# A change to a kernel

A Trainium2 kernel in raw Bass. Each change is traced through the code before it is run; then its result is given, and at the end why.

## The inputs

From the reference program:

~~~python
kernel_name = 'mk_adaln_d1_jaxref_r4_a2eb44'
~~~

The reference program's inputs, by name, type and shape:

~~~text
L0_attn_x: float32 [8, 1024, 256]
L0_attn_wq: float32 [256, 256]
L0_attn_aq: float32 [16, 256]
L0_attn_bq: float32 [256, 16]
L0_attn_wk: float32 [256, 256]
L0_attn_ak: float32 [16, 256]
L0_attn_bk: float32 [256, 16]
L0_attn_wv: float32 [256, 256]
L0_attn_av: float32 [16, 256]
L0_attn_bv: float32 [256, 16]
L0_attn_wo: float32 [256, 256]
L0_attn_ao: float32 [16, 256]
L0_attn_bo: float32 [256, 16]
L0_ffn_Wg: float32 [4, 256]
L0_ffn_bg: float32 [4]
L0_ffn_Wi: float32 [1024, 256]
L0_ffn_Wo: float32 [256, 1024]
L0_ffn_A: float32 [4, 4, 256]
L0_ffn_B: float32 [4, 1024, 4]
L0_c: float32 [8, 256]
L0_wmod: float32 [256, 1536]
~~~

## The kernel

This version passes the check below. Parts that the changes do not touch are left out, as marked.

~~~python
from contextlib import ExitStack
# ... lines 2 to 7 stand in the diff
ACT = mybir.ActivationFunctionType
AX = mybir.AxisListType
P = 128
DH = 16
HG = 4
# ... lines 13 to 15 left out
KS = SPLIT * DH
# ... lines 17 to 27 left out
UNITS = attention_units()
NU = len(UNITS)
GROUPS = 4
MAX_BANKS = 3
# ... lines 32 to 53 left out
def pe_cost(step):
    if step[0] == "mx":
# ... lines 56 to 62 stand in the diff
    steps = max_steps()
    if 0 < k < LATE_MAXIMA or first_batch and g == 0 and k < LATE_MAXIMA:
# ... lines 65 to 71 left out
def opened(name, *a):
    steps = [(name, *a)]
    while steps[-1][0] in GOES_ON:
        steps.append((GOES_ON[steps[-1][0]], *a))
    return steps + [("vs", *a)] * (name == "va")
# ... lines 77 to 96 stand in the diff
        spare = [opened(*p) for p in pj[len(PJ_UNITS):]] * pre
        dense = ffn
# ... lines 99 to 105 stand in the diff
                slots[u] += opened(*p)
            for i, u in enumerate(V_UNITS):
                slots[u] += opened("va", i)
        else:
            for i in range(STAT_PARTS):
# ... lines 111 to 135 stand in the diff
        c, kt = UNITS[k]
        mx = unit_maxima(u, pre and not post, lead)
        following = []
        if u + 1 < GROUPS * NU or lead:
            following = score_steps((u + 1) // NU % 2, *UNITS[(u + 1) % NU])
        if k in HALF_READ and (pre or g < 2):
# ... lines 142 to 147 stand in the diff
            held = [together.pop()]
        begun = len([s for s in together if s[0] in ("fb", "fa")])
# ... lines 150 to 153 left out
        beside = chains[u]
# ... lines 155 to 161 left out
            if s[0] == "mx" and s[2:] == max_steps()[-1]:
# ... lines 163 to 168 left out
    at = {s: i for i, s in enumerate(plan)}
    if pre:
# ... lines 171 to 189 stand in the diff
def chain_steps(names):
    parts = {"ls": STAT_PARTS, "ln": NORM_PARTS, "ro": ROUTE_PARTS}
    return [(n, i) for n in names for i in range(parts[n[:2]])]
# ... lines 193 to 214 stand in the diff
            plan += [(name, half, ft + i) for i in range(2) for name in ("fa", "fx")]
            plan += [("fb", half, ft + i) for i in range(2)]
        plan += [s for t in range(4) for s in opened("wa", half, t)]
# ... lines 218 to 223 stand in the diff
        names.append(f"bank{bank}")
    if step[0] in DENSE and step[0] not in GOES_ON or step[0] in CLOSES:
# ... lines 226 to 254 left out
        bank = None
# ... lines 256 to 259 left out
        elif s in open_at:
# ... lines 261 to 269 left out
def walk(eng, batches, run, late=None, passes=(), until=None):
    counts = {}
    bank_next = [0]
    def phase(plan, it):
        steps, bank_next[0] = with_banks(plan, bank_next[0])
        held_back = []
        for s, bank in steps:
            def done(name, now=dict(counts)):
                return now.get(name, 0)
# ... lines 279 to 286 left out
            for n in tallied(s, bank):
# ... lines 288 to 294 stand in the diff
    phase(body_plan(pre=True, post=False, lead=True, ahead=True), 0)
    for it in range(1, batches - 1):
        phase(body_plan(pre=True, post=True, lead=True, ahead=it + 2 < batches), it)
    phase(body_plan(pre=False, post=True, lead=False, ahead=False), batches - 1)
    phase(epilogue_plan(), batches)
# ... lines 300 to 305 stand in the diff
    F = Wi.shape[0]
    E, RK, _ = A.shape
    T = S // P
    KC = D // P
    FT = F // P
    HB = S // 2
# ... lines 312 to 315 left out
    out_t = out.rearrange("b (t p) d -> b t p d", p=P)
# ... lines 317 to 329 stand in the diff
        bg_b = sb("bg_b", [P, E])
        prio = sb("prio", [P, T, E])
        mod_t = sb("mod_t", [P, NB, 8])
# ... lines 333 to 352 stand in the diff
        ratio_b = sb("ratio_b", [P, 2, HB])
        low_st = sb("low_st", [P, 2, S], BF16)
# ... lines 355 to 364 left out
        nt = sb("nt", [P, 4, T])
# ... lines 366 to 371 left out
        x2n = hid[:, :, :].rearrange("p a b -> p (a b)")[:, 0:T * D].rearrange("p (t d) -> p t d", t=T)
        hid_f = hid[:, :, :].rearrange("p a b -> p (a b)")
        wi_raw = hid_f[:, 0:FT * D].rearrange("p (t d) -> p t d", t=FT)
        wo_raw = hid_f[:, FT * D:2 * FT * D].rearrange("p (t f) -> p t f", t=KC)
# ... lines 376 to 398 stand in the diff
        dense = ctx.enter_context(nc.psum_tensor("dense", [P, 2, HB], F32))
# ... lines 400 to 410 left out
        v_d = nc.dram_tensor("values_scratch", [2, S, D], F32, kind="Internal").ap()
# ... lines 412 to 421 left out
        gates_out = sem("gates_out")
# ... lines 423 to 427 left out
        norm1_ready = sem("norm1_ready")
        norm2_ready = sem("norm2_ready")
        norm_chain = sem("norm_chain")
        dense_full = sem("dense_full")
# ... lines 432 to 437 stand in the diff
        part3_ready = sem("part3_ready")
        rows_chain = sem("rows_chain")
        ROW_LINKS = 2 * ROW_QUERIES + 2
        blank_out = sem("blank_out")
        stack_in = [[sem(f"stack_in{s}{half}") for half in range(2)] for s in range(2)]
        parts_out = [sem(f"parts_out{i}") for i in range(2)]
# ... lines 444 to 453 left out
        v_out = [sem(f"v_out{i}") for i in range(2)]
        vg_in = [sem(f"vg_in{i}") for i in range(2)]
        pv_done = sem("pv_done")
        ov_free = sem("ov_free")
# ... lines 458 to 467 left out
        WNAMES = "qkvo"
        NORM_LINKS = 2 * T + 1 + 2 + 3 * 3 + 1
# ... lines 470 to 473 left out
        def _(sp):
# ... lines 475 to 493 left out
            def run(step, done, it, bank):
                kind, *a = step
                db, db_b = dense_bank(bank)
                if kind == "xin":
                    after(sp, dense_full, done("full"))
                    sp.dma_start(xin[:, :, :], x_t[(done("xin") + 1) % NB]).then_inc(xin_in, 16)
                elif kind == "xl":
# ... lines 501 to 509 stand in the diff
                elif kind == "ps":
                    ot, later = a
                    sp.wait_ge(part3_ready, done("pj") - later)
                    for s in range(2):
# ... lines 514 to 520 stand in the diff
                    after(sp, scores_ready, done("qk"))
                    sp.wait_ge(parts_out[ot], done(f"ps{ot}") * (2 * 16))
                    rows = slice(lower * HG * DH, (lower + 1) * HG * DH)
                    cols = slice(half * HB, (half + 1) * HB)
                    sp.wait_ge(blank_out, 16)
# ... lines 526 to 533 left out
                elif kind == "vs":
                    i = a[0]
# ... lines 536 to 542 stand in the diff
                    for i in range(2):
                        sp.wait_ge(v_out[i], 16 * done(f"vs{i}"))
                    sp.wait_ge(consts_ready, 7)
                    rows = v_d[done("vg") // GROUPS % 2].rearrange("(t p) d -> p t d", p=P)
                    for j in range(HG):
                        head = slice((HG * g + j) * DH, (HG * g + j + 1) * DH)
                        sp.dma_start(v_g[:, g % 2, :, j, 0:DH], rows[:, :, head]).then_inc(vg_in[g % 2], 16)
# ... lines 550 to 561 left out
        def _(pool):
# ... lines 563 to 601 left out
            def run(step, done, it, bank):
                kind, *a = step
                if kind == "qk":
                    slot, ch, kt, h0, heads = a
                    if kt // 4 == ch and h0 + heads == HG:
                        par = UNITS.index((ch, kt)) % 2
                        pool.wait_ge(exp_done, done("qk") + 1)
                        after(pool, fenced, done("qk diagonal"))
                        nc.gpsimd.tensor_tensor(fence[:, 0:1], fence[:, 1:2], fence[:, 2:3],
                                                ALU.mult).then_inc(fenced, 1)
                        tri = probs[:, par, :, 0:P]
                        nc.gpsimd.affine_select(
                            out=tri, in_=tri, compare_op=ALU.is_ge, fill=0.0, base=0,
# ... lines 615 to 625 stand in the diff
                    nc.gpsimd.tensor_tensor(hid[:, ft, :], hid[:, ft, :], second[:, ft % 2, :],
                                            ALU.add).then_inc(hid_ready, 1)
                elif kind == "op":
                    i = a[0]
                    half = i // 2
                    pool.wait_ge(x1_in[half], 16 * done(f"xl{half}"))
                    pool.wait_ge(dense_free[bank], done(f"bank{bank}"))
# ... lines 633 to 642 left out
        def _(pe):
            def setup(i, db, db_b):
# ... lines 645 to 692 left out
                elif i == 17:
                    pe.wait_ge(expert_in, 16 * (1 + E))
                    for k in range(KC):
                        last = nc.tensor.transpose(db[:, k * 32:(k + 1) * 32], r_raw[0:32, k * P:(k + 1) * P],
                                                   ident[0:32, 0:32])
                elif i == 18:
                    pe.wait_ge(setup_chain, 17)
                    for t in range(FT):
# ... lines 701 to 719 stand in the diff
                return last
            def run(step, done, it, bank):
                kind, *a = step
                db, db_b = dense_bank(bank)
# ... lines 724 to 756 left out
                elif kind == "pv":
# ... lines 758 to 760 left out
                    if kt == 0:
                        after(pe, ov_free, done("ov"))
                        pe.wait_ge(vg_in[slot], HG * 16 * done(f"vg{slot}"))
                    pe.wait_ge(exp_done, done("scored") + len(score_steps(slot, ch, kt)))
                    if kt // 4 == ch:
                        pe.wait_ge(masked, done("pv diagonal") + 1)
                    for j in range(HG):
                        last = nc.tensor.matmul(ov[32 * j:32 * j + 32, HB - n:HB], v_g[:, slot, kt, j, :],
                                                probs[:, par, j, 0:n],
# ... lines 770 to 778 stand in the diff
                    nc.tensor.matmul(db[:, :], b_stack[0:KS, ft * P:(ft + 1) * P],
                                     low_st[0:KS, 0, half * HB:(half + 1) * HB], start=False,
                                     stop=True).then_inc(base_full, 1)
                elif kind == "fb":
                    half, ft = a
                    pe.wait_ge(relu_done, done("fb") + 1)
# ... lines 785 to 787 left out
                elif kind == "w":
                    half, t = a
                    for ft in range(FT // 2, FT):
                        if t == 0 and ft in (FT // 2, FT - 2):
                            pe.wait_ge(hid_ready, done("fb") - (2 if ft < FT - 2 else 0))
                        last = nc.tensor.matmul(db[:, 0:D], hid[:, ft, t * P:(t + 1) * P], wo_t[:, ft, :],
                                                start=False, stop=(ft == FT - 1))
                    last.then_inc(dense_full, 1)
                elif kind in DENSE:
                    if needs_all(step):
                        evacuated(pe, done)
                    else:
                        after(pe, dense_free[bank], done(f"bank{bank}"))
# ... lines 801 to 811 stand in the diff
                        k, half = divmod(a[0], 2)
# ... lines 813 to 819 stand in the diff
                    elif kind == "mt":
                        pe.wait_ge(route_ready, done("routed"))
                        for t in range(T):
                            last = nc.tensor.transpose(db_b[0:KS, t * P:(t + 1) * P],
                                                       low_w[:, a[0], t].rearrange("p s n -> p (s n)"), ident_b[:, :])
                    elif kind == "nm":
                        pe.wait_ge(negm_split, done("ms"))
                        for t in range(T):
# ... lines 828 to 837 stand in the diff
                            for j in range(4):
                                last = nc.tensor.matmul(db[32 * j:32 * j + 32, 0:D], rout_t[:, k, :],
                                                        c_t[:, k, j * D:(j + 1) * D],
                                                        start=(k == 0), stop=(k == KC - 1))
                    elif kind == "rx":
                        for s in range(2):
# ... lines 844 to 849 stand in the diff
                        half, t = a
                        for ft in range(FT // 2):
                            if (t, ft) == (0, 0):
                                pe.wait_ge(hid_ready, done("fb") - FT // 2)
# ... lines 854 to 859 left out
        def _(act):
            def setup(i, db, db_b, done):
                if i == 0:
                    act.wait_ge(cond_in, 16)
                    nc.scalar.activation(c_sig[0:NB, :], c_raw[0:NB, :], ACT.Exp, scale=-1.0).then_inc(cond_exp, 1)
                act.wait_ge(dense_full, done("full") + 1)
                if i == 0:
                    return nc.scalar.copy(cond_t, db[:, 0:KC * NB].rearrange("p (k b) -> p k b", k=KC))
                if i == 1:
                    return nc.scalar.copy(mod_t[:, :, :].rearrange("p b n -> p n b"),
                                          db[:, 0:8 * NB].rearrange("p (n b) -> p n b", b=NB))
                if i == 2:
                    return nc.scalar.copy(gate_raw[0:NB, :], db[0:NB, :])
                if i <= 4:
# ... lines 874 to 880 stand in the diff
                if i <= 16:
                    return nc.scalar.copy(wo_t[:, 2 * (i - 13):2 * (i - 13) + 2, :],
                                          db[:, :].rearrange("p (k d) -> p k d", k=2))
                if i == 17:
                    return nc.scalar.copy(rout_t[:, :, :], db[:, 0:KC * 32].rearrange("p (k n) -> p k n", k=KC))
                if i == 18:
                    return nc.scalar.copy(b_stack[0:KS, :], db_b[0:KS, :])
            def run(step, done, it, bank):
                kind, *a = step
                db, db_b = dense_bank(bank)
                if kind == "qk":
# ... lines 892 to 896 left out
                    act.wait_ge(scores_ready, done("qk") + 1)
                    nc.scalar.activation(probs[:, par, h0:h0 + heads, 0:n],
                                         st[:, score_bank(ch, kt, h0), 0:heads * n].rearrange("p (j q) -> p j q", q=n),
                                         ACT.Exp, scale=SCORE_SCALE).then_inc(exp_done, 1)
# ... lines 901 to 907 stand in the diff
                        act.wait_ge(route_diff, done("routed") + 1)
                        nc.scalar.activation(rv[:, 1], rv[:, 0], ACT.Exp).then_inc(route_exp, 1)
                    return
                if kind == "su":
                    if a[0] == 1:
                        act.wait_ge(rows_chain, ROW_LINKS)
                        for i, stack in enumerate((q_st, k_st)):
# ... lines 915 to 921 stand in the diff
                    return
                if kind not in ("t1", "t2", "pj", "vp", "ct", "rt", "mt", "rb", "fx", "nm"):
# ... lines 924 to 949 stand in the diff
                    nc.scalar.copy(c_t[:, k, half * HB:(half + 1) * HB], db[:, :]).then_inc(dense_free[bank], 1)
                elif kind == "rt":
                    nc.scalar.copy(rout_sb[:, :], db[:, 0:D]).then_inc(dense_free[bank], 1)
                elif kind == "mt":
                    nc.scalar.copy(low_st[0:KS, a[0], :], db_b[0:KS, :]).then_inc(dense_free[bank], 1)
                elif kind == "rb":
                    nc.scalar.copy(ratio_b[:, a[0], :], db[:, :]).then_inc(dense_free[bank], 1)
# ... lines 957 to 960 left out
        def _(dve):
# ... lines 962 to 1030 left out
            def route(n, i):
# ... lines 1032 to 1079 left out
                else:
# ... lines 1081 to 1089 left out
                    nc.vector.tensor_tensor(stack[:, :, 5, :], left, stack[:, :, 2, :],
                                            ALU.subtract).then_inc(route_ready, 1)
                assert k[0] == (5, 9, 14, 15, 18, ROUTE_LINKS)[i], k[0]
            def run(step, done, it, bank):
# ... lines 1094 to 1099 stand in the diff
                        setup_gates()
                        dve.wait_ge(consts_ready, 7)
                    elif a[0] == N_PROJECTION_SETUP:
                        setup_expert()
                elif kind == "ls1":
                    if a[0] == 0:
                        dve.wait_ge(xin_in, 16 * (done("ls1 all") + 1))
                    norm_stats(xin, a[0])
                elif kind in ("ln1", "ln2"):
                    if a[0] == 0:
# ... lines 1110 to 1113 left out
                        else:
# ... lines 1115 to 1126 stand in the diff
                elif kind == "ro":
                    if a[0] == 0:
# ... lines 1129 to 1142 left out
                elif kind == "ms":
                    dve.wait_ge(max_free, done("mx"))
                    nc.vector.tensor_tensor(negm[:, 4:T, :], negm[:, 4:T, :], negm_left[:, :, :],
                                            ALU.min).then_inc(negm_ready, 1)
                    dve.wait_ge(negm_ready, done("ms") + 1)
                    nc.vector.tensor_copy(m_w[:, :, :, 0], negm[:, :, :]).then_inc(negm_hi, 1)
                    dve.wait_ge(negm_hi, done("ms") + 1)
                    nc.vector.tensor_tensor(m_w[:, :, :, 1], negm[:, :, :], m_w[:, :, :, 0],
# ... lines 1151 to 1157 stand in the diff
                    nc.vector.tensor_tensor(rest[:, par, :], db[:, :], dst[:, 0, :],
                                            ALU.subtract).then_inc(dense_free[bank], 1)
                    dve.wait_ge(dense_free[bank], done(f"bank{bank}"))
                    nc.vector.tensor_copy(dst[:, 1, :], rest[:, par, :]).then_inc(part2_ready, 1)
                elif kind == "ce":
                    g, ch = a
# ... lines 1164 to 1211 left out
def kernel(**inputs):
# ... lines 1213 to 1217 left out
    for name in _INS:
        a = np.ascontiguousarray(inputs[name])
        arrays[f"in_{name}"] = a
        args.append(nc.dram_tensor(f"in_{name}", a.shape, mybir.dt.from_np(a.dtype), kind="ExternalInput").ap())
    x = inputs["L0_attn_x"]
    args.append(nc.dram_tensor("out_x", x.shape, F32, kind="ExternalOutput").ap())
# ... lines 1224 to 1226 left out
~~~

## The check

Each version is built for the chip and then run in the instruction-level simulator with its race detector on. The run must end, and the outputs must be finite and agree with the reference within bounds. A version can fail by a data race, a semaphore race, a deadlock, NaN or inf, wrong values, a read of memory that it has not written, or a refusal by the build. The simulator fills memory that was never written with NaN and refuses most reads of bytes that still belong to an earlier tile. The race detector takes semaphore waits and drains, with what follows from them, as order. Queue order serves between TensorE's matmuls and transposes, except in the row-tile case below; on another engine it does not order a compute instruction's write after an earlier compute instruction's read, whatever the distance. It also counts as data races, when nothing orders them, two engines on one PSUM bank and 32-partition quadrant, reads included; two matmuls from different row tiles of one tiling mode into one bank and quadrant; and two Pool instructions in which different Q7 cores both read or both write the same 16 partitions, the cores being counted from each operand's start partition. A wait on an engine's compute instruction covers its earlier compute instructions. Most reads of SBUF or PSUM bytes last written under another tensor's name are refused, padding included.

## Change 1, to the kernel above

~~~diff
--- before.py
+++ after.py
@@ -2,6 +2,7 @@
 import concourse.bass as bass
 from concourse import mybir
 F32 = mybir.dt.float32
+F32R = mybir.dt.float32r
 BF16 = mybir.dt.bfloat16
 I32 = mybir.dt.int32
 ALU = mybir.AluOpType
@@ -56,7 +57,7 @@
         _, _, _, heads, qt, chunk = step
         return max_keys(qt, chunk) * heads / 2.4
     return {"ct": 520, "oa": 875, "op": 875, "t1": 520, "t2": 520, "rt": 1000, "rx": 200, "mt": 500, "rb": 300,
-            "pa": 875, "pj": 875, "va": 875, "vp": 875, "fa": 875, "fx": 1095, "fb": 220, "wa": 875, "w": 875,
+            "pa": 640, "pj": 640, "va": 680, "vp": 680, "fa": 640, "fx": 860, "fb": 220, "wa": 875, "w": 875,
             "ce": 500, "nm": 600}.get(step[0], 0)
 def unit_maxima(u, first_batch, lead):
     g, k = divmod(u, NU)
@@ -77,20 +78,30 @@
 def body_plan(pre, post, lead, ahead):
     slots = {u: [] for u in range(GROUPS * NU)}
     chains = {u: [] for u in range(GROUPS * NU)}
+    begins = {u: [] for u in range(GROUPS * NU)}
     pj = [("pa", w, ot, half) for ot in range(2) for half in range(2) for w in "qk"]
     extra = {}
     if post:
         slots[1] += [("ct", i) for i in range(4)]
         for i in range(4):
             slots[2 + i] += opened("oa", i)
-            chains[4 + i].append(("ls2", i))
-        for i, u in enumerate((7, 8, 8, 8, 9, 9, 9)):
+            chains[5 + i].append(("ls2", i))
+        for i, u in enumerate((9, 9, 9, 10, 10, 11, 11)):
             chains[u].append(("ln2", i))
-        slots[10] += [("t2", i) for i in range(4)]
-        slots[11] += [("rt",), ("rx",)]
-        for i, u in enumerate((12, 12, 13, 13, 14, 14)):
+        slots[12] += [("t2", i) for i in range(4)]
+        if pre:
+            for half in range(2):
+                chains[half].append(("hs", half))
+            for i in range(4):
+                begins[3 + i].append(("hl", i))
+        for i in range(4):
+            begins[14 + i].append(("ch", i))
+            begins[16 + i].append(("cs", i))
+        slots[13] += [("rt",), ("rx",)]
+        for i, u in enumerate((14, 15, 16, 17, 18, 19)):
             chains[u].append(("ro", i))
-        slots[16] += [("mt", v) for v in range(2)] + [("rb", half) for half in range(2)]
+        for i, p in enumerate((("mt", 0), ("mt", 1), ("rb", 0), ("rb", 1))):
+            slots[21 + i].append(p)
         ffn = []
         for half in range(2):
             ffn += [opened("fa", half, ft) for ft in range(8)] + [opened("wa", half, t) for t in range(4)]
@@ -99,7 +110,7 @@
         for at, q in zip(PJ_SLOTS, spare):
             dense = dense[:at] + [q] + dense[at:]
         for i, q in enumerate(dense):
-            slots[17 + 30 * i // len(dense)] += q
+            slots[21 + 26 * i // len(dense)] += q
     if pre:
         if post:
             for u, p in zip(PJ_UNITS, pj):
@@ -111,25 +122,27 @@
                 chains[i // 2].append(("ls1", i))
             for i in range(NORM_PARTS):
                 chains[2 + i // 4].append(("ln1", i))
-            slots[4] += [("t1", i) for i in range(4)] + [("xin",)]
+            slots[4] += [("t1", i) for i in range(4)]
+            chains[5] += [("hs", half) for half in range(2)]
+            for i in range(4):
+                begins[6 + i].append(("hl", i))
             for i, p in enumerate(pj):
-                slots[5 + 2 * i] += opened(*p)
+                slots[8 + 2 * i if i < 4 else 23 + i] += opened(*p)
             for i in range(4):
-                slots[6 + 2 * i] += opened("va", i)
+                slots[10 + i] += opened("va", i)
         extra[PS_UNITS[0]] = ("ps", 0, 0)
         extra[PS_UNITS[1]] = ("ps", 1, 0)
-    if ahead and post:
-        extra[3] = ("xin",)
     if ahead:
+        extra[31] = ("xin",)
         for i in range(STAT_PARTS):
-            chains[39 + i // 2].append(("ls1", i))
+            chains[35 + i].append(("ls1", i))
         for i in range(NORM_PARTS):
-            chains[41 + i // 2].append(("ln1", i))
+            chains[42 + i // 2].append(("ln1", i))
         slots[46] += [("t1", i) for i in range(4)]
     plan = []
     if post:
         plan.append(("xl", 1))
-    extra[34] = ("xl", 0)
+    extra[37] = ("xl", 0)
     held = []
     for u in range(GROUPS * NU):
         g, k = divmod(u, NU)
@@ -142,6 +155,7 @@
             plan.append(("rs", g % 2, HALF_READ.index(k), (g + 2) % GROUPS))
         if u in extra:
             plan.append(extra[u])
+        plan += begins[u]
         together = held + slots[u]
         held = []
         if together and together[-1][0] == "fb" and u + 1 < GROUPS * NU:
@@ -171,19 +185,21 @@
         assert at["vp", 3] < at["vg", 0]
         assert at["rs", 1, 1, GROUPS - 1] < at["ps", 1, 0] < at["rs", 1, 0, 1]
         assert at["pj", "k", 0, 1] < at["ps", 0, 0] < at["rs", 0, 0, 0] and at["pj", "k", 1, 1] < at["ps", 1, 0]
+        assert at["ps", 0, 0] < at["pa", "q", 1, 0]
     if ahead:
         assert at["vp", 3] < at["t1", 0] and at["ln1", NORM_PARTS - 1] < at["t1", 0]
+        assert at["vp", 3] < at["xin",] and at["pj", "k", 1, 1] < at["xin",]
     if post:
         assert at["op", 3] < at["ls2", 3] and at["ln2", NORM_PARTS - 1] < at["t2", 0]
         assert at["rx",] < at["ro", 0] and at["ro", ROUTE_PARTS - 1] < at["mt", 0]
     return plan
-POOL_IDLE = frozenset("mx pv qk nm ce ov vg ms rs t1 t2 ls1 ls2 ln1 ln2 ro ct rt rx".split())
+POOL_IDLE = frozenset("mx pv qk nm ce ov vg ms rs t1 t2 ls1 ls2 ln1 ro ct rt rx hs".split())
 LATE_MAXIMA = 9
 SHORT_STEPS = 10
-PJ_UNITS = (0, 6, 10, 11, 15)
-PJ_SLOTS = (5, 9, 13)
-V_UNITS = (7, 8, 12, 13)
-PS_UNITS = (17, 36)
+PJ_UNITS = ()
+PJ_SLOTS = (0, 1, 2, 3, 9, 10, 11, 12)
+V_UNITS = (10, 15, 19, 20)
+PS_UNITS = (25, 38)
 STAT_PARTS = 4
 NORM_PARTS = 7
 ROUTE_PARTS = 6
@@ -193,22 +209,23 @@
 def prologue_plan():
     pj = [[s for half in range(2) for w in "qk" for s in opened("pa", w, ot, half)] for ot in range(2)]
     plan = [("su", i) for i in range(N_PROJECTION_SETUP)]
-    plan += chain_steps(("ls1", "ln1")) + [("t1", i) for i in range(4)] + [("xin",)]
+    plan += chain_steps(("ls1", "ln1")) + [("t1", i) for i in range(4)]
+    plan += [s for half in range(2) for s in (("hs", half), ("hl", 2 * half), ("hl", 2 * half + 1))] + [("xin",)]
     values = [opened("va", i) for i in range(4)]
     plan += values[0] + values[1] + pj[0] + [("ps", 0, 0)]
     plan += values[2] + values[3] + [("rs", g, half, g) for g in range(2) for half in range(2)] + [("vg", 0)]
-    plan += pj[1][:6] + [("su", N_PROJECTION_SETUP)]
-    beside = [pj[1][6:]] + [[("su", i)] for i in range(N_PROJECTION_SETUP + 1, N_SETUP)]
+    plan += [("su", i) for i in range(N_PROJECTION_SETUP, N_SETUP)]
     mx = [("mx", 0, *s) for s in max_steps()]
-    for i, s in enumerate(beside):
-        plan += s + mx[4 * i:4 * i + 4]
-    assert 4 * len(beside) >= len(mx)
+    tiles = len(pj[1]) // 2
+    for i in range(tiles):
+        plan += mx[len(mx) * i // tiles:len(mx) * (i + 1) // tiles] + pj[1][2 * i:2 * i + 2]
     plan += [("ms",), ("ps", 1, 0), ("nm", 0)] + score_steps(0, *UNITS[0])
     return plan
 def epilogue_plan():
     plan = [("xl", 1), ("ce", GROUPS - 1, 1)] + [("ct", i) for i in range(4)]
     plan += [s for i in range(4) for s in opened("oa", i)]
-    plan += chain_steps(("ls2", "ln2")) + [("t2", i) for i in range(4)] + [("rt",), ("rx",)] + chain_steps(("ro",))
+    plan += chain_steps(("ls2", "ln2")) + [("t2", i) for i in range(4)] + [("rt",), ("rx",)]
+    plan += [("ch", i) for i in range(4)] + [("cs", i) for i in range(4)] + chain_steps(("ro",))
     plan += [("mt", v) for v in range(2)] + [("rb", half) for half in range(2)]
     for half in range(2):
         for ft in range(0, 8, 2):
@@ -218,6 +235,7 @@
     return plan
 N_PROJECTION_SETUP = 9
 N_SETUP = 19
+SPLIT_SETUP = (5, 6, 7, 9, 10, 11, 12)
 def tallied(step, bank):
     names = [step[0]]
     if step[0] in DENSE:
@@ -288,7 +306,9 @@
                 counts[n] = counts.get(n, 0) + 1
             if s[0] in ("mt", "rb"):
                 counts["turned"] = counts["full"]
-            if s[0] in ("vp", "rx"):
+            if s[0] == "rt":
+                counts["rt full"] = counts["full"]
+            if s[0] in ("vp", "rx", "t1", "t2"):
                 counts[f"{s[0]} bank{bank}"] = counts[f"bank{bank}"]
         assert not held_back
     phase(prologue_plan(), -1)
@@ -300,6 +320,8 @@
 def after(eng, sem, value):
     if value > 0:
         eng.wait_ge(sem, value)
+def of_half(count, half):
+    return (count - 1) // 4 * 4 + 2 * half + 2
 def adaln_block(nc, x, wq, aq, bq, wk, ak, bk, wv, av, bv, wo, ao, bo, Wg, bg, Wi, Wo, A, Bm, c, wmod, out):
     NB, S, D = x.shape
     R = aq.shape[0]
@@ -317,13 +339,20 @@
     with ExitStack() as ctx:
         def sb(name, shape, dt=F32):
             return ctx.enter_context(nc.sbuf_tensor(name, shape, dt))
+        def shared(name, shape, rounded, rounded_shape):
+            with nc.sbuf_tensor(name, shape, F32) as whole:
+                at = whole
+            return at, sb(rounded, rounded_shape, F32R)
         def sem(name):
             return ctx.enter_context(nc.semaphore(name))
         ident = sb("ident", [P, P])
         ident_b = sb("ident_b", [P, P], BF16)
         causal_rows = sb("causal_rows", [P, 2, P], BF16)
-        w_t = sb("w_t", [P, 4, KC, D])
-        wi_t = sb("wi_t", [P, KC, F])
+        w_hi = sb("w_hi", [P, 3, KC, D], F32R)
+        w_out = sb("w_out", [P, KC, D])
+        w_lo = sb("w_lo", [P, 3, KC, D], F32R)
+        wi_t = sb("wi_t", [P, KC, F], F32R)
+        wi_lo = sb("wi_lo", [P, KC, F], F32R)
         wo_t = sb("wo_t", [P, FT, D])
         rout_t = sb("rout_t", [P, KC, 32])
         b_stack = sb("b_stack", [P, F], BF16)
@@ -333,20 +362,20 @@
         mod1 = sb("mod1", [P, 4])
         mod2 = sb("mod2", [P, 4])
         gates_b = sb("gates_b", [P, 2 * D])
-        xin = sb("xin", [P, T, D])
+        xin, xin_r = shared("xin", [P, T, D], "xin_r", [P, T * D])
         x1 = sb("x1", [P, T, D])
-        h_t = sb("h_t", [P, KC, S])
+        h_t, h_lo = shared("h_t", [P, KC, S], "h_lo", [P, KC, S])
         ctx_n = sb("ctx_n", [P, T, D])
-        c_t = sb("c_t", [P, KC, S])
-        v_rows = sb("v_rows", [P, 2, 2, D])
+        c_t, c_lo = shared("c_t", [P, KC, S], "c_lo", [P, KC, S])
+        c_hi = sb("c_hi", [P, KC, S], F32R)
         v_g = sb("v_g", [P, 2, T, HG, 32])
-        q_part = sb("q_part", [P, 2, 3, S], BF16)
-        k_part = sb("k_part", [P, 2, 3, S], BF16)
+        q_part = sb("q_part", [P, 3, S], BF16)
+        k_part = sb("k_part", [P, 3, S], BF16)
         rest = sb("rest", [P, 2, HB])
         q_st = sb("q_st", [P, 2, HG, S], BF16)
         k_st = sb("k_st", [P, 2, HG, S], BF16)
         probs = sb("probs", [P, 2, HG, HB])
-        o_sb = sb("o_sb", [P, 2, HB])
+        o_sb = sb("o_sb", [P, HB])
         hid = sb("hid", [P, FT, HB])
         second = sb("second", [P, 2, HB])
         ob = sb("ob", [P, 2, D])
@@ -376,23 +405,27 @@
         probs_f = probs[:, :, :, :].rearrange("p a b c -> p (a b c)")
         wmod_sb = probs_f[:, 0:KC * 6 * D].rearrange("p (k n) -> p k n", k=KC)
         a_pad = probs_f[:, KC * 6 * D:KC * 6 * D + 4 * D].rearrange("p (m d) -> p m d", m=4)
-        qp_f = q_part[:, :, :, :].rearrange("p a b c -> p (a b c)").bitcast(F32)
-        w_raw = qp_f[:, 0:4 * KC * D].rearrange("p (m t d) -> p m t d", m=4, t=KC)
-        bt_pad = qp_f[:, 2048:2048 + 4 * D].rearrange("p (m d) -> p m d", m=4)
-        kp_f = k_part[:, :, :, :].rearrange("p a b c -> p (a b c)").bitcast(F32)
-        b_raw = kp_f[:, 0:128].rearrange("p (m t r) -> p m t r", m=4, t=KC)
+        w_raw = ctx_n[:, :, :].rearrange("p t d -> p (t d)").rearrange("p (m t d) -> p m t d", m=4, t=KC)
+        x1_f = x1[:, :, :].rearrange("p t d -> p (t d)")
+        bt_pad = x1_f[:, 0:4 * D].rearrange("p (m d) -> p m d", m=4)
+        b_raw = x1_f[:, 4 * D:4 * D + 128].rearrange("p (m t r) -> p m t r", m=4, t=KC)
+        cond_t = x1_f[:, 1152:1152 + KC * NB].rearrange("p (k b) -> p k b", k=KC)
+        gate_raw = x1_f[:, 1280:1280 + 2 * D]
         low_f = low_st[:, :, :].rearrange("p a b -> p (a b)").bitcast(F32)
         eb_raw = low_f[:, 0:FT * DH].rearrange("p (t n) -> p t n", t=FT)
         eb_rest = low_f[:, FT * DH:2 * FT * DH].rearrange("p (t n) -> p t n", t=FT)
         r_raw = low_f[:, 2 * FT * DH:2 * FT * DH + D]
         eb_w = low_st[:, 1, 0:FT * KS].rearrange("p (t s n) -> p t s n", t=FT, s=SPLIT)
-        c_raw = kp_f[:, 1280:1536]
-        c_sig = kp_f[:, 1536:1792]
-        c_sil = kp_f[:, 1792:2048]
-        cond_t = kp_f[:, 2048:2048 + KC * NB].rearrange("p (k b) -> p k b", k=KC)
-        gate_raw = kp_f[:, 2304:2304 + 2 * D]
-        gate_abs = o_sb[:, 0, :]
-        gate_sgn = o_sb[:, 1, :]
+        second_f = second[:, :, :].rearrange("p a b -> p (a b)")
+        c_raw = second_f[:, 0:D]
+        c_sig = second_f[:, D:2 * D]
+        c_sil = second_f[:, 2 * D:3 * D]
+        gate_abs = ratio_b[:, 0, :]
+        gate_sgn = ratio_b[:, 1, :]
+        v_rows = [f.rearrange("p (a t d) -> p a t d", a=2, t=2)
+                  for f in (second_f, hid_f[:, T * D:T * D + 4 * D])]
+        h_hi = [f.rearrange("p (h k n) -> p h k n", h=2, k=KC)
+                for f in (c_hi[:, :, :].rearrange("p k n -> p (k n)"), xin_r[:, :])]
         st = ctx.enter_context(nc.psum_tensor("st", [P, SCORE_BANKS, HB], F32))
         ov = ctx.enter_context(nc.psum_tensor("ov", [P, HB], F32))
         mxs = ctx.enter_context(nc.psum_tensor("mxs", [P, MAX_BANKS, HB], F32))
@@ -432,6 +465,11 @@
         dense_free = [sem(f"dense_free{i}") for i in range(2)]
         base_full = sem("base_full")
         relu_done = sem("relu_done")
+        weight_hi = sem("weight_hi")
+        h_high = sem("h_high")
+        h_split = sem("h_split")
+        c_high = sem("c_high")
+        c_split = sem("c_split")
         part1_ready = sem("part1_ready")
         rest_ready = sem("rest_ready")
         part2_ready = sem("part2_ready")
@@ -501,9 +539,9 @@
                     half = a[0]
                     batch = done(f"xl{half}")
                     sp.wait_ge(out_ready, done("w") + 1)
+                    sp.wait_ge(gates_out, 16)
                     rows = slice(half * T // 2, (half + 1) * T // 2)
                     sp.dma_start(x1[:, rows, :], x_t[batch][:, rows, :]).then_inc(x1_in[half], 16)
-                    sp.wait_ge(gates_out, 16)
                     cols = slice(half * D, (half + 1) * D)
                     sp.dma_start(gates_b[:, cols], gates_d[batch, cols].partition_broadcast(P)
                                  ).then_inc(gates_in[half], 16)
@@ -514,7 +552,7 @@
                         for half in range(2):
                             after(sp, stack_in[s][half], done(f"rs{s}{half}") * ((2 * SPLIT + 1) * 16))
                     for dst, src in ((q_d, q_part), (k_d, k_part)):
-                        sp.dma_start(dst[ot], src[:, ot, :, :]).then_inc(parts_out[ot], 16)
+                        sp.dma_start(dst[ot], src[:, :, :]).then_inc(parts_out[ot], 16)
                 elif kind == "rs":
                     slot, half, g = a
                     ot, lower = divmod(g, 2)
@@ -536,7 +574,7 @@
                     for b in range(2):
                         after(sp, dense_free[b], done(f"vp bank{b}"))
                     rows = v_d[done("vs") // 4 % 2].rearrange("(t p) d -> p t d", p=P)
-                    sp.dma_start(rows[:, 2 * i:2 * i + 2, :], v_rows[:, i % 2]).then_inc(v_out[i % 2], 16)
+                    sp.dma_start(rows[:, 2 * i:2 * i + 2, :], v_rows[it >= 0][:, i % 2]).then_inc(v_out[i % 2], 16)
                 elif kind == "vg":
                     g = a[0]
                     after(sp, pv_done, done("pv") - VG_UNIT - 1)
@@ -615,11 +653,35 @@
                             pattern=[[0, HG], [1, P]], channel_multiplier=-1).then_inc(masked, 1)
                 elif kind == "pj":
                     which, ot, half = a
-                    dst = (q_part if which == "q" else k_part)[:, ot, :, half * HB:(half + 1) * HB]
+                    dst = (q_part if which == "q" else k_part)[:, :, half * HB:(half + 1) * HB]
                     par = 0 if which == "q" else 1
                     pool.wait_ge(part2_ready, done("pj") + 1)
                     nc.gpsimd.tensor_tensor(dst[:, 2, :], rest[:, par, :], dst[:, 1, :],
                                             ALU.subtract).then_inc(part3_ready, 1)
+                elif kind == "hl":
+                    half, k = divmod(a[0], 2)
+                    cols = slice(half * HB, (half + 1) * HB)
+                    pool.wait_ge(h_high, of_half(KC * done("hs"), half))
+                    nc.gpsimd.tensor_tensor(h_lo[:, k, cols], h_t[:, k, cols], h_hi[it >= 0][:, half, k, :].bitcast(F32),
+                                            ALU.subtract).then_inc(h_split, 1)
+                elif kind == "ln2" and a[0] >= 3:
+                    pool.wait_ge(norm_chain, (done("normed") + 1) * NORM_LINKS)
+                    for t in range(2 * a[0] - 6, 2 * a[0] - 4):
+                        last = nc.gpsimd.tensor_scalar(x2n[:, t, :], x1[:, t, :], nt[:, 1, t:t + 1],
+                                                       nt[:, 3, t:t + 1], ALU.mult, ALU.add)
+                    last.then_inc(norm2_ready, 1)
+                elif kind in ("ch", "cs"):
+                    half, k = divmod(a[0], 2)
+                    cols = slice(half * HB, (half + 1) * HB)
+                    if kind == "ch":
+                        for i in range(2):
+                            after(pool, dense_free[i], done(f"t2 bank{i}"))
+                        nc.gpsimd.tensor_copy(c_hi[:, k, cols], c_t[:, k, cols]).then_inc(c_high, 1)
+                    else:
+                        pool.wait_ge(dense_full, done("rt full"))
+                        pool.wait_ge(c_high, done("cs") + 1)
+                        nc.gpsimd.tensor_tensor(c_lo[:, k, cols], c_t[:, k, cols], c_hi[:, k, cols].bitcast(F32),
+                                                ALU.subtract).then_inc(c_split, 1)
                 elif kind == "fb":
                     half, ft = a
                     pool.wait_ge(dense_free[bank], done(f"bank{bank}"))
@@ -701,19 +763,32 @@
                         last = nc.tensor.transpose(db_b[0:KS, t * P:(t + 1) * P],
                                                    eb_w[:, t].rearrange("p s n -> p (s n)"), ident_b[:, :])
                 return last
-            def project(db, k, which, ot, half):
-                return nc.tensor.matmul(db[:, :], w_t[:, WNAMES.index(which), k, ot * P:(ot + 1) * P],
-                                        h_t[:, k, half * HB:(half + 1) * HB], start=(k == 0), stop=(k == KC - 1))
-            def token_rows(db, n, kind, i):
-                src, m = (h_t, 2) if kind == "vp" else (c_t, 3)
+            def project(db, k, which, ot, half, it):
+                high, low = h_hi[it >= 0][:, half, k, :], h_lo[:, k, half * HB:(half + 1) * HB]
+                m, cols = WNAMES.index(which), slice(ot * P, (ot + 1) * P)
+                for i, (w, h) in enumerate(((w_hi, high), (w_hi, low), (w_lo, high))):
+                    last = nc.tensor.matmul(db[:, :], w[:, m, k, cols], h, start=(k == 0 and i == 0),
+                                            stop=(k == KC - 1 and i == 2))
+                return last
+            def value_rows(db, n, i, it):
                 t = 2 * i + n
                 for k in range(KC):
-                    last = nc.tensor.matmul(db[:, n * D:(n + 1) * D], src[:, k, t * P:(t + 1) * P],
-                                            w_t[:, m, k, :], start=(k == 0), stop=(k == KC - 1))
+                    high = h_hi[it >= 0][:, t // 4, k, t % 4 * P:(t % 4 + 1) * P]
+                    low = h_lo[:, k, t * P:(t + 1) * P]
+                    for j, (h, w) in enumerate(((high, w_hi), (high, w_lo), (low, w_hi))):
+                        last = nc.tensor.matmul(db[:, n * D:(n + 1) * D], h, w[:, 2, k, :],
+                                                start=(k == 0 and j == 0), stop=(k == KC - 1 and j == 2))
+                return last
+            def output_rows(db, n, i):
+                t = 2 * i + n
+                for k in range(KC):
+                    last = nc.tensor.matmul(db[:, n * D:(n + 1) * D], c_t[:, k, t * P:(t + 1) * P],
+                                            w_out[:, k, :], start=(k == 0), stop=(k == KC - 1))
                 return last
             def hidden(db, k, half, ft):
-                nc.tensor.matmul(db[:, :], wi_t[:, k, ft * P:(ft + 1) * P], c_t[:, k, half * HB:(half + 1) * HB],
-                                 start=(k == 0), stop=False)
+                rows, cols = slice(ft * P, (ft + 1) * P), slice(half * HB, (half + 1) * HB)
+                for i, (w, c) in enumerate(((wi_t, c_hi), (wi_t, c_lo), (wi_lo, c_hi))):
+                    nc.tensor.matmul(db[:, :], w[:, k, rows], c[:, k, cols], start=(k == 0 and i == 0), stop=False)
             def turned(db, f):
                 for t in range(4):
                     last = nc.tensor.transpose(db[:, t * P:(t + 1) * P], f(t), ident[:, :])
@@ -770,9 +845,11 @@
                                                 start=(kt == 0), stop=(kt == 4 * ch + 3))
                     last.then_inc(pv_done, 1)
                 elif kind == "pj":
-                    project(db, 1, *a).then_inc(dense_full, 1)
-                elif kind in ("vp", "op"):
-                    token_rows(db, 1, kind, *a).then_inc(dense_full, 1)
+                    project(db, 1, *a, it).then_inc(dense_full, 1)
+                elif kind == "vp":
+                    value_rows(db, 1, *a, it).then_inc(dense_full, 1)
+                elif kind == "op":
+                    output_rows(db, 1, *a).then_inc(dense_full, 1)
                 elif kind == "fx":
                     half, ft = a
                     hidden(db, 1, half, ft)
@@ -801,11 +878,11 @@
                     if kind == "su":
                         last = setup(a[0], db, db_b)
                     elif kind == "t1":
-                        k, half = divmod(a[0], 2)
+                        half, k = divmod(a[0], 2)
                         pe.wait_ge(norm1_ready, APPLIED * (done("ls1 all") - 1) + 2 * half + 2)
                         last = turned(db, lambda t: xin[:, 4 * half + t, k * P:(k + 1) * P])
                     elif kind == "t2":
-                        k, half = divmod(a[0], 2)
+                        half, k = divmod(a[0], 2)
                         pe.wait_ge(norm2_ready, APPLIED * (done("ls2 all") - 1) + 2 * half + 2)
                         last = turned(db, lambda t: x2n[:, 4 * half + t, k * P:(k + 1) * P])
                     elif kind == "ct":
@@ -813,7 +890,7 @@
                         last = turned(db, lambda t: ctx_n[:, 4 * half + t, k * P:(k + 1) * P])
                     elif kind == "ce":
                         pe.wait_ge(ov_free, done("ov"))
-                        last = turned(db, lambda t: o_sb[:, a[1], t * P:(t + 1) * P])
+                        last = turned(db, lambda t: o_sb[:, t * P:(t + 1) * P])
                     elif kind == "rb":
                         pe.wait_ge(route_ready, done("routed"))
                         last = turned(db, lambda t: ratio_w[:, 4 * a[0] + t, :])
@@ -828,10 +905,15 @@
                             last = nc.tensor.transpose(db_b[0:2 * HG, t * P:(t + 1) * P],
                                                        m_w[:, t].rearrange("p j s -> p (j s)"), ident_b[:, :])
                     elif kind == "pa":
-                        project(db, 0, *a)
+                        pe.wait_ge(h_split, of_half(done("hl"), a[2]))
+                        project(db, 0, *a, it)
                         return
-                    elif kind in ("va", "oa"):
-                        token_rows(db, 0, "vp" if kind == "va" else "op", *a)
+                    elif kind == "va":
+                        pe.wait_ge(h_split, of_half(done("hl"), a[0] // 2))
+                        value_rows(db, 0, *a, it)
+                        return
+                    elif kind == "oa":
+                        output_rows(db, 0, *a)
                         return
                     elif kind == "rt":
                         for k in range(KC):
@@ -844,6 +926,7 @@
                             last = nc.tensor.transpose(db[:, s * P:(s + 1) * P], rout_sb[:, s * P:(s + 1) * P],
                                                        ident[:, :])
                     elif kind == "fa":
+                        pe.wait_ge(c_split, of_half(done("cs"), a[0]))
                         hidden(db, 0, *a)
                         return
                     elif kind == "wa":
@@ -874,7 +957,8 @@
                     return nc.scalar.mul(bt_pad[0:R, 2 * (i - 3):2 * (i - 3) + 2, :],
                                          db[0:R, :].rearrange("p (m d) -> p m d", m=2), LORA_SCALE)
                 if i <= 8:
-                    return nc.scalar.copy(w_t[:, i - 5, :, :], db[:, :].rearrange("p (k d) -> p k d", k=KC))
+                    return nc.scalar.copy(w_hi[:, i - 5, :, :] if i < 8 else w_out[:, :, :],
+                                          db[:, :].rearrange("p (k d) -> p k d", k=KC))
                 if i <= 12:
                     k, half = divmod(i - 9, 2)
                     return nc.scalar.copy(wi_t[:, k, half * HB:(half + 1) * HB], db[:, :])
@@ -901,7 +985,7 @@
                     return
                 if kind == "ov":
                     act.wait_ge(pv_done, done("pv"))
-                    nc.scalar.copy(o_sb[:, a[0], :], ov[:, :]).then_inc(ov_free, 1)
+                    nc.scalar.copy(o_sb[:, :], ov[:, :]).then_inc(ov_free, 1)
                     return
                 if kind == "ro":
                     if a[0] == 0:
@@ -915,7 +999,7 @@
                             act.dma_start(stack[KS:P, :, :, :].rearrange("p s j (t n) -> p (s j t) n", n=P),
                                           causal_rows[KS:P, i, :].unsqueeze(1).broadcast_to([P - KS, 2 * HG * T, P])
                                           ).then_inc(ones_ready, 16)
-                    setup(a[0], db, db_b, done).then_inc(dense_free[bank], 1)
+                    setup(a[0], db, db_b, done).then_inc(weight_hi if a[0] in SPLIT_SETUP else dense_free[bank], 1)
                     if a[0] == 5:
                         act.wait_ge(setup_chain, 10)
                         act.dma_start(gates_d, gate_raw[0:NB, :]).then_inc(gates_out, 16)
@@ -924,26 +1008,27 @@
                     return
                 if kind == "fx":
                     half, ft = a
+                    if (half, ft) == (0, FT // 2):
+                        for i in range(2):
+                            after(act, v_out[i], 16 * done(f"vs{i}"))
                     act.wait_ge(base_full, done("fx") + 1)
                     nc.scalar.activation(hid[:, ft, :], db[:, :], ACT.Relu).then_inc(relu_done, 1)
                     return
                 act.wait_ge(dense_full, done("full") + 1)
                 if kind in ("t1", "t2"):
-                    k, half = divmod(a[0], 2)
+                    half, k = divmod(a[0], 2)
                     dst, mod = (h_t, mod1) if kind == "t1" else (c_t, mod2)
                     nc.scalar.activation(dst[:, k, half * HB:(half + 1) * HB], db[:, :], ACT.Identity,
                                          scale=mod[:, 2 + k:3 + k], bias=mod[:, k:k + 1]).then_inc(dense_free[bank], 1)
                 elif kind == "pj":
                     which, ot, half = a
-                    dst = (q_part if which == "q" else k_part)[:, ot, :, half * HB:(half + 1) * HB]
-                    if isinstance(it, int) and it < 0:
-                        act.wait_ge(gates_out, 16)
-                        act.wait_ge(blank_out, 16)
-                    after(act, parts_out[ot], done(f"ps{ot}") * (2 * 16))
+                    dst = (q_part if which == "q" else k_part)[:, :, half * HB:(half + 1) * HB]
+                    for i in range(2):
+                        after(act, parts_out[i], done(f"ps{i}") * (2 * 16))
                     nc.scalar.copy(dst[:, 0, :], db[:, :]).then_inc(part1_ready, 1)
                 elif kind == "vp":
                     after(act, v_out[a[0] % 2], 16 * done(f"vs{a[0] % 2}"))
-                    nc.scalar.copy(v_rows[:, a[0] % 2],
+                    nc.scalar.copy(v_rows[it >= 0][:, a[0] % 2],
                                    db[:, :].rearrange("p (t d) -> p t d", t=2)).then_inc(dense_free[bank], 1)
                 elif kind == "ct":
                     k, half = divmod(a[0], 2)
@@ -1094,6 +1179,17 @@
                 kind, *a = step
                 db, db_b = dense_bank(bank)
                 if kind == "su":
+                    if a[0] in SPLIT_SETUP:
+                        dve.wait_ge(weight_hi, SPLIT_SETUP.index(a[0]) + 1)
+                        if a[0] < N_PROJECTION_SETUP:
+                            m = a[0] - 5
+                            nc.vector.tensor_tensor(w_lo[:, m, :, :], db[:, :].rearrange("p (k d) -> p k d", k=KC),
+                                                    w_hi[:, m, :, :].bitcast(F32), ALU.subtract).then_inc(dense_free[bank], 1)
+                        else:
+                            k, half = divmod(a[0] - N_PROJECTION_SETUP, 2)
+                            cols = slice(half * HB, (half + 1) * HB)
+                            nc.vector.tensor_tensor(wi_lo[:, k, cols], db[:, :], wi_t[:, k, cols].bitcast(F32),
+                                                    ALU.subtract).then_inc(dense_free[bank], 1)
                     if a[0] == 0:
                         setup_before()
                     elif a[0] == 3:
@@ -1115,12 +1211,18 @@
                             nc.vector.tensor_copy(mod2[:, :], mod_t[:, it - 1, 4:8])
                     if a[0] < 3:
                         normalise(done("normed"), a[0])
-                    else:
-                        src, dst, ready = (xin, xin, norm1_ready) if kind == "ln1" else (x1, x2n, norm2_ready)
+                    elif kind == "ln1":
                         for t in range(2 * a[0] - 6, 2 * a[0] - 4):
-                            last = nc.vector.tensor_scalar(dst[:, t, :], src[:, t, :], nt[:, 1, t:t + 1],
+                            last = nc.vector.tensor_scalar(xin[:, t, :], xin[:, t, :], nt[:, 1, t:t + 1],
                                                            nt[:, 3, t:t + 1], ALU.mult, ALU.add)
-                        last.then_inc(ready, 1)
+                        last.then_inc(norm1_ready, 1)
+                elif kind == "hs":
+                    half = a[0]
+                    for i in range(2):
+                        after(dve, dense_free[i], done(f"t1 bank{i}"))
+                    for k in range(KC):
+                        nc.vector.tensor_copy(h_hi[it >= 0][:, half, k, :], h_t[:, k, half * HB:(half + 1) * HB]
+                                              ).then_inc(h_high, 1)
                 elif kind == "ls2":
                     dve.wait_ge(x1_ready, done("op"))
                     norm_stats(x1, a[0])
@@ -1151,7 +1253,7 @@
                                             ALU.subtract).then_inc(negm_split, 1)
                 elif kind == "pj":
                     which, ot, half = a
-                    dst = (q_part if which == "q" else k_part)[:, ot, :, half * HB:(half + 1) * HB]
+                    dst = (q_part if which == "q" else k_part)[:, :, half * HB:(half + 1) * HB]
                     par = 0 if which == "q" else 1
                     dve.wait_ge(part1_ready, done("pj") + 1)
                     after(dve, part3_ready, done("pj") - 1)
~~~

### Trace

1. Hunks in order.
   - F32R is added and the `pe_cost` values change.
   - `body_plan`: `begins` is added; ls2, ln2, t2, rt and ro move later. The four `mt`/`rb` steps spread over slots 21 to 24, and dense work goes to `21 + 26 * i // len(dense)`. The pj, va, xin, xl, ls1 and ln1 units move.
   - Asserts, `POOL_IDLE` and the unit constants change; `PJ_UNITS` becomes empty. The prologue and epilogue gain hs, hl, ch and cs.
   - Counts "rt full" and "t1/t2 bank" are added, with `of_half`.
   - `shared` aliases xin/xin_r, h_t/h_lo and c_t/c_lo. w_t becomes w_hi, w_lo and w_out; wi_lo and c_hi are new. q_part, k_part and o_sb are halved.
   - Setup scratch moves to ctx_n, x1, second and ratio_b; v_rows moves to second and hid. There are five new semaphores.
   - SP, Pool, PE, ACT and DVE bodies follow these.

2. Space. w +6144, wi_lo +8192, c_hi +8192, v_rows -4096, q_part and k_part -12288, o_sb -2048: net +4096 bytes. The hidden tensors prevent a total, so nothing is concluded.

3. Are the aliases read under the wrong name? `hs` reads h_t and writes h_hi. `hl` reads h_t and writes h_lo over the same bytes. Its wait is `h_high >= of_half(KC*done("hs"), half)`. Prologue half 0: count 2 gives 2. Half 1: count 4 gives 4. Phase 0: count 8 gives 6 and 8. Each covers the DVE read of that half, and the halves are disjoint. No later h_t read precedes the next t1.

4. xin_r: `hs` in phases >= 0 overwrites xin. The wait on `t1 bank{i}` for both banks follows the ACT evacuations of all t1, which follow the PE reads of xin. The reload at unit 31 waits `dense_full >= done("full")`. Middle phase: dense has 24+8=32 entries, and the last pj at index 12 gives 21+9=30. In phase 0 the last pj is at slot 23+7=30. Both precede 31.

5. c path. ch0 to ch3 are at units 14 to 17 and cs0 to cs3 at 16 to 19. cs waits for the count after rt, so PE has finished reading c_t, and for `c_high` count n+1. c_hi's earlier readers on PE are matmuls before t2, covered by the t2 evacuation wait. This orders.

6. q_part is now single. pj of ot 1 must follow ps 0. Middle phase: the fourth pj is at index 3, unit 23; ps 0 is at 25; the fifth is at index 9, unit 28. ACT waits `parts_out[i]` for both, and DVE and Pool follow through part1_ready and part2_ready. Phase 0: the fourth is at slot 14, the fifth at 27. The HALF_READ assert depends on a hidden constant.

7. v_rows in hid_f[2048:3072] is ft 4 and 5. vp is at 10, 15, 19, 20, after the previous w; ACT's `dense_full` wait covers those PE reads. fx (0,4) waits both v_out. In second, later writers follow v_out through SP's vg, vg_in and PE. The blank_out wait of pj is gone; the source of that transfer is in hidden lines.

8. Setup split. su 5, 6, 7 and 9 to 12: ACT increments weight_hi and DVE waits index+1 (su 9: 4), then increments dense_free once. Counts per bank stay one per step. PSUM is read by ACT, then by DVE, in order. su 9 runs its split before `setup_expert`, whose first printed consumer is su 18, so there is no cycle.

9. Pool ln2: x1 and nt are read after `norm_chain`; x2n is written after the previous w through op, x1_ready and DVE. The tally of "normed" is hidden. `tensor_scalar` here has SBUF operands only, legal for GpSimd. ov rewriting o_sb waits for pv_done; the position of ce before that pv is hidden.

10. xl 0 at unit 37 needs half 0's w. Middle: index 19 gives 21+15=36. Last body: index 11 gives 21+11=32. Both are earlier.

11. Do `mt` and `rb` still precede every FFN step? Middle phase: the first fa has index 4, so 21+26*4//32=24. Slot 24 already holds rb 1 in front of it, and mt0, mt1, rb0 are at 21, 22, 23. That is right.

12. Last body phase, `pre=False, post=True`: `spare = [...] * pre` is empty, so dense is ffn with 24 entries. Index 0 lands at 21, index 1 at 21+26//24=22, index 2 at 23. Slot 21 is [mt0, fa0, fx0, fb0]. As the last entry is fb, `held = [together.pop()]` carries fb0 to unit 22, where `together = held + slots[u]` gives [fb0, mt1, fa1, fx1, fb1]. fb1 is held to unit 23: [fb1, rb0, ...]. So fb0 precedes mt1 and rb0, and fb1 precedes rb0. The old plan put all four at 16 and the FFN from 17.

13. Consequence. mt1 writes `low_st[0:KS, 1, :]` and rb0 writes `ratio_b[:, 0, :]`. The fb matmul and its scaled evacuation are hidden, but fx uses low_st index 0, so index 1 and ratio_b have fb as their natural consumers. Waits count only earlier plan steps ("turned" then includes only mt0), so no wait can cover the later mt1 and rb0. fb0 then uses the previous batch's second-expert rows and both use its ratios for half 0 of batch NB-2. Those bytes are initialised, so the results are finite but wrong. No printed assert bars this: `ro < mt 0` holds.

14. Could it be a race as well? mt1's ACT write waits dense_full after fb0's PE read, so that pair is ordered. rb0 follows fb1 in the other bank. If DVE reads ratio_b for fb1, ACT's rb write waits only on PE, unless `needs_all` covers rb, which is hidden. A race is possible there, not established.

15. Weighing: the aliases and new semaphores close. The last body phase's order is broken on every schedule and gives stale routing data. A race report on ratio_b is the runner-up. The forecast is wrong values in the second-to-last batch.

Verdict before the run: it gives wrong values (chance of passing: 22 in 100).

### Result

The version failed with a data race.

~~~text
RaceCondition: Single-core race (core 0)
WRITE(ratio_b) without proper synchronization with prior op READ(ratio_b) which is DVE instruction #2501, but this WRITE is only synchronized with DVE instructions through #2498.
Prior Instruction I-28743 : DVE TensorScalarPtr wait:S[dense_full]>=507 out=[dt.float32@second_set+512:[[1024, 128], [1, 512]]] in=[dt.float32@dense_set:[[1024, 128], [1, 512]], 0, dt.float32@ratio_b_set:[[1024, 128], [1, 512]]] op0=AluOpType.max reverse0=False op1=AluOpType.mult reverse1=False apply_transpose=False is_tensor_scalar_addr=False is_scalar_tensor_tensor=True is_tensor_tensor_scan=False negate_second_output=False  update:S[dense_free0]++1
Current Instruction I-23432 : ACT TensorCopy wait:S[dense_full]>=508 out=[dt.float32@ratio_b_set:[[1024, 128], [1, 512]]] in=[dt.float32@dense_set+512:[[1024, 128], [1, 512]]]  update:S[dense_free1]++1
~~~

## Trying a fix

Steps 12 to 14 found it: DVE #2501 is `fb` 1 reading `ratio_b` half 0 (`dense_full` 507), and ACT's copy at 508 is `rb` 0, behind it. The last body phase needs all four `mt`/`rb` steps before unit 21; unit 20 follows `ro` 5 and leaves the FFN spread alone.

~~~diff
--- before.py
+++ after.py
@@ -102,5 +102,5 @@
             chains[u].append(("ro", i))
         for i, p in enumerate((("mt", 0), ("mt", 1), ("rb", 0), ("rb", 1))):
-            slots[21 + i].append(p)
+            slots[21 + i if pre else 20].append(p)
         ffn = []
         for half in range(2):
~~~

In the last body phase `ro` 5 stands at unit 19, the four turns at unit 20 and the first `fa` at 21, so no `fb` precedes its ratios or low rows. Middle phases and the epilogue are unchanged, as are space and semaphores. Four turns shared one slot before the change too. What remains is a fault hidden behind this one, in the epilogue or in the accuracy of the three-product F32R sums; a pass is likelier than not. Chance of passing: 74 in 100.

The patched version passed the check.

The pass confirms that the order was the fault, and the patch cures it, though it was not run on a chip. "needs all four `mt`/`rb` steps before unit 21" is false: unit 21 itself would do, since its turns are appended ahead of the first `fa`. The last body phase gives up the spread of the turns. Naming the DVE read as `fb` rests partly on left-out lines.

## Why change 1 failed

A write on another engine must be ordered after the earlier read of its bytes, by semaphore waits or drains. Here `fb` 1 stands before `rb` 0, in the other bank, and the waits of `rb` 0 reach DVE only through #2498, short of that read. Waits that count steps already placed cannot make `fb` 1 wait for an `rb` 0 that stands behind it in the plan. The Trainium skill's architecture overview likewise says that engines are ordered only by semaphores, so the hazard exists on a chip. Before the change, one fixed slot, 16, held all four turns and the FFN began at 17, whatever the length of `dense`.

The trace in hindsight. Steps 11 to 13 found the misplaced order, and their arithmetic holds: 24 for the first `fa` of the middle phase, and 21, 22, 23 for the first three entries of the last. The error is in the ranking of steps 14 and 15. Step 14 named the very pair, `rb` 0 after `fb` 1 in the other bank, then called it "possible there, not established". Step 15 put the value comparison first.

The printed ACT line for `rb` has only the `dense_full` wait, and the printed `rb` branch of PE adds only `route_ready`. The race report came in place of a comparison of outputs, so a race on a misordered buffer should have been ranked ahead of stale values. The scope of `needs_all` and the DVE read are in lines left out, so full certainty was not available.

The stale values were not run to a comparison; the patched version removes them by the same move.

To carry over. When producer steps are spread over slots beside consumers whose spacing depends on a list length, recompute both positions for each flag combination. A consumer that comes first reads the earlier contents. Where in addition no wait orders the producer's write after that read, as for `rb` 0 but not for `mt` 1 behind the PE read of `fb` 0, expect a data race before any value comparison.
